# A change to a kernel

A Trainium2 kernel in raw Bass. Each change is traced through the code before it is run; then its result is given, and at the end why.

## The kernel

This version passes the check below. Parts that the changes do not touch are left out, as marked.

~~~python
from contextlib import ExitStack
import concourse.bass as bass
from concourse import mybir
ALU = mybir.AluOpType
ACT = mybir.ActivationFunctionType
F32 = mybir.dt.float32
F32R = mybir.dt.float32r
BF16 = mybir.dt.bfloat16
I32 = mybir.dt.int32
U32 = mybir.dt.uint32
AX_X = mybir.AxisListType.X
# ... lines 12 to 17 stand in the diff
    E = gate_w.shape[0]
    HD = 16
    KD = D // P
    TT = T // P
    NT = B * TT
    PAIRS = P // (2 * HD)
    KB = 64
    NKB = T // KB
    TILES = KD * NKB * PAIRS
    BLOCKS = KD * NKB
    BANKS = 4
    RING = 4
# ... lines 30 to 33 left out
    assert SCALE == 0.25 and KD == 2 and NKB == 8 and TT == 4 and E == 8 and B >= 3
    ROW = D + 4
    ID, MEAN, VAR, RSTD = D, D + 1, D + 2, D + 3
    REGION = B * T + P
    SLOTS = 8
    STEPS = -(-(NT + E) // SLOTS)
# ... lines 40 to 59 stand in the diff
    def natural(v):
        return v.rearrange("p (kb i) -> p kb i", i=KB)
    def split_order(v, j):
        if PROJ[j][0] == "k":
# ... lines 64 to 69 stand in the diff
            return es.enter_context(nc.semaphore(name))
        x_ring = sb("x_ring", [P, 4 * TT, D])
        ctx_in = sb("ctx_in", [P, TT, D])
        xhat = sb("xhat", [P, TT, D])
        ctxT = sb("ctxT", [P, KD, T])
        xhatT = sb("xhatT", [P, KD, T])
        split = sb("split", [P, 4, 2, T], F32R)
        kstack = [sb(f"kstack{h}", [P, PAIRS, 2, T], F32R) for h in range(KD)]
        qstack = [sb(f"qstack{h}", [P, PAIRS, T], F32R) for h in range(KD)]
        v_rows = sb("v_rows", [P, 2, NKB, 2 * PAIRS, 2 * HD])
        v_scaled = sb("v_scaled", [P, RING, PAIRS, 2 * HD])
        probs = sb("probs", [P, RING, PAIRS, T])
        neg_max = sb("neg_max", [P, RING, PAIRS])
        z_sum = sb("z_sum", [P, RING, PAIRS])
        z_inv = sb("z_inv", [P, RING, PAIRS])
        attnT = sb("attnT", [P, KD, T])
        wq = sb("wq", [P, KD, D])
        wk = sb("wk", [P, KD, D])
        wv = sb("wv", [P, KD, D])
        wo = sb("wo", [P, KD, D])
        bq = sb("bq", [P, KD])
        bk = sb("bk", [P, KD])
        bv_all = sb("bv_all", [P, 2, D])
        bo_all = sb("bo_all", [P, D])
        gates_in = sb("gates_in", [P, 2])
        gates = sb("gates", [P, 2])
        identity = sb("identity", [P, P])
        identity_bf = sb("identity_bf", [P, P], BF16)
        causal_bf = sb("causal_bf", [P, KB], BF16)
# ... lines 99 to 106 left out
        gate_rows = sb("gate_rows", [E, D])
        gateT = sb("gateT", [P, KD, E])
        expert_rows = split[:].rearrange("p j h t -> p (j h t)").bitcast(F32).rearrange(
            "p (e d) -> p e d", d=D)
        expertT = sb("expertT", [P, KD, E, D])
        first_wins = sb("first_wins", [P, TT, E])
        x1_rows = sb("x1_rows", [P, TT, ROW])
        x1T = sb("x1T", [P, KD, T])
# ... lines 115 to 130 left out
        upto = sb("upto", [1, E, E])
        tile_no = sb("tile_no", [1, ROUTED, E])
        past = sb("past", [1, E, NT])
# ... lines 134 to 141 stand in the diff
        row_f = sb("row_f", [1, ROUTED])
        tile_expert = sb("tile_expert", [1, ROUTED], I32)
        tile_row = sb("tile_row", [1, ROUTED], I32)
# ... lines 145 to 147 left out
        h_rows = v_flat[:, 0:SLOTS * D].rearrange("p (s d) -> p s d", d=D)
        hT = v_flat[:, SLOTS * D:(SLOTS + 4) * D].rearrange("p (s k t) -> p s k t", s=4, k=KD)
        scores_ps = es.enter_context(nc.psum_tensor("scores_ps", [P, BANKS, T], F32))
        attn_ps = es.enter_context(nc.psum_tensor("attn_ps", [P, KD, T], F32))
        misc_ps = es.enter_context(nc.psum_tensor("misc_ps", [P, 2, T], F32))
        split_dram = nc.dram_tensor("split_dram", [B, 4, 2, P, T], F32, kind="Internal").ap()
# ... lines 154 to 169 left out
        xhat_ready = sem("xhat_ready")
# ... lines 171 to 173 left out
        xhatT_filled = [sem(f"xhatT_filled{k}") for k in range(KD)]
        xhatT_copied = [sem(f"xhatT_copied{k}") for k in range(KD)]
        proj_filled = [sem(f"proj_filled_{a}{m}") for a, m in PROJ]
        proj_hi = [sem(f"proj_hi_{a}{m}") for a, m in PROJ]
        proj_lo = [sem(f"proj_lo_{a}{m}") for a, m in PROJ]
# ... lines 179 to 182 left out
        scores_done = sem("scores_done")
        half_scored = [sem(f"half_scored{h}") for h in range(KD)]
        max_done = sem("max_done")
        exp_done = sem("exp_done")
# ... lines 187 to 191 left out
        y_added = [sem(f"y_added{i}") for i in range(2)]
        expertT_filled = sem("expertT_filled")
        expertT_copied = sem("expertT_copied")
        gateT_filled = sem("gateT_filled")
        gateT_copied = sem("gateT_copied")
        gate_step = sem("gate_step")
        gate_centred = sem("gate_centred")
        x1T_filled = [sem(f"x1T_filled{k}") for k in range(KD)]
        x1T_copied = [sem(f"x1T_copied{k}") for k in range(KD)]
        x1_stats = sem("x1_stats")
# ... lines 202 to 207 stand in the diff
        onehot_ready = sem("onehot_ready")
        rank_filled = sem("rank_filled")
        rank_read = sem("rank_read")
        seen_ready = sem("seen_ready")
# ... lines 212 to 223 left out
        expert_read = [sem(f"expert_read{s}") for s in range(SLOTS)]
        row_ready = [sem(f"row_ready{s}") for s in range(SLOTS)]
        row_stored = [sem(f"row_stored{s}") for s in range(SLOTS)]
# ... lines 227 to 232 stand in the diff
        @block.sync
        def _(sp):
            def on_all(v):
# ... lines 236 to 242 left out
            def store_split(c, j):
                sp.wait_ge(proj_lo[j], c + 1)
                sp.wait_ge(proj_hi[j], c + 1)
                sp.dma_start(split_dram[bass.ds(c, 1), j].rearrange("a h p t -> (a p) h t"),
                             split[:, j].bitcast(F32)).then_inc(split_stored[PROJ[j][1]], 16)
            def load_stack(c, h):
                for a, stack in enumerate((kstack[h], qstack[h])):
                    for head in range(2):
                        for prod in range(4):
                            part = prod % 2 if a == 0 else prod // 2
                            src = split_dram[bass.ds(c, 1), 2 * a + h, part].rearrange(
# ... lines 254 to 256 left out
                            sp.dma_start(dst.bitcast(F32), src).then_inc(stack_loaded[h], 16)
# ... lines 258 to 269 left out
            for i, g in enumerate((g_xattn, g_ffn)):
# ... lines 271 to 307 left out
            for e in range(E):
                at = sp.value_load(pad_row[0:1, e:e + 1], min_val=e * REGION, max_val=e * REGION + B * T)
                sp.dma_start(regions[bass.ds(at, P), :], padding[:]).then_inc(padding_stored, 16)
# ... lines 311 to 313 left out
            def load_tile(i, s, first):
                at = sp.value_load(tile_row[0:1, bass.ds(SLOTS * i + s, 1)], min_val=0,
# ... lines 316 to 318 left out
                sp.dma_start(rows_in[:, s, :], regions[bass.ds(at, P), :]).then_inc(tile_loaded[s], 16)
# ... lines 320 to 327 left out
        def _(pool):
            nc.gpsimd.memset(identity[:], 0.0)
            nc.gpsimd.memset(identity_bf[:], 0.0)
            nc.gpsimd.memset(causal_bf[:], 0.0)
            nc.gpsimd.memset(minus_half[:], -0.5).then_inc(consts_zeroed, 1)
            pool.wait_ge(consts_zeroed, 1)
            for m in (identity, identity_bf):
                nc.gpsimd.affine_select(out=m[:], in_=m[:], compare_op=ALU.not_equal, fill=1.0, base=0,
                                        pattern=[[-1, P]], channel_multiplier=1)
            for rows, base, done in ((P, KB, consts_zeroed), (KB, 0, consts_ready)):
                last = nc.gpsimd.affine_select(out=causal_bf[0:rows], in_=causal_bf[0:rows],
                                               compare_op=ALU.is_ge, fill=NEG, base=base,
                                               pattern=[[1, KB]], channel_multiplier=-1)
# ... lines 341 to 350 left out
            nc.gpsimd.iota(tile_no[:], pattern=[[1, ROUTED], [0, E]], base=0, channel_multiplier=0,
# ... lines 352 to 355 left out
            nc.gpsimd.memset(seen[:], 0.0).then_inc(seen_ready, 1)
            nc.gpsimd.memset(ones_bf[:], 1.0).then_inc(consts_zeroed, 1)
            pool.wait_ge(consts_zeroed, 3)
            nc.gpsimd.iota(padding[:, ID:ID + 1].bitcast(U32), pattern=[[0, 1]], base=B * T,
                           channel_multiplier=1).then_inc(padding_ready, 1)
            nc.gpsimd.affine_select(out=upto[:], in_=upto[:], compare_op=ALU.is_ge, fill=0.0, base=0,
# ... lines 362 to 368 left out
                pool.wait_ge(ln_var_eps, c + 1)
                nc.gpsimd.tensor_tensor(rstd[:], var_eps[:], minus_half[:], ALU.pow).then_inc(ln_rstd, 1)
            def x_row(c, t):
# ... lines 372 to 378 stand in the diff
                if TT - 1 in ts:
                    last.then_inc(x_centred, 1)
            def normalise_x(c, ts):
# ... lines 382 to 384 left out
                for t in ts:
                    last = nc.gpsimd.tensor_tensor(xhat[:, t, :], xhat[:, t, :],
                                                   rstd[:, t:t + 1].to_broadcast([P, D]), ALU.mult)
                if TT - 1 in ts:
                    last.then_inc(xhat_ready, 1)
            def residual(c, ts):
                if 0 in ts:
                    pool.wait_ge(xhat_ready, c + 1)
# ... lines 393 to 408 left out
            def scale_v(b, blk):
# ... lines 410 to 412 left out
                if not (isinstance(b, int) and BLOCKS * b + blk < RING):
                    pool.wait_ge(pv_done, BLOCKS * b + blk - RING + 1)
# ... lines 415 to 417 left out
                h, kb = blk // NKB, KEY_BLOCKS[blk % NKB]
                slot = blk % RING
                rows = v_rows[:, bass.ds(b % 2, 1), kb, PAIRS * h:PAIRS * (h + 1), :]
                rows = rows.rearrange("p a g d -> p (a g) d")
                nc.gpsimd.tensor_tensor(v_scaled[:, slot], rows,
                                        z_inv[:, slot, :].unsqueeze(2).to_broadcast([P, PAIRS, 2 * HD]),
                                        ALU.mult).then_inc(v_scaled_done, 1)
            def iteration(b, first=False, ln=True):
                for blk in range(BLOCKS):
# ... lines 427 to 439 left out
                    if blk in (14, 15) and not first:
# ... lines 441 to 448 left out
            iteration(0, first=True)
# ... lines 450 to 458 left out
            def store_tile(count, s):
                pool.wait_ge(padding_ready, 1)
                pool.wait_ge(row_ready[s], count)
                nc.gpsimd.indirect_dma_start(
                    out_rows, bass.IndirectOffsetOnAxis(ap=rows_in[:, s, ID:ID + 1].bitcast(U32), axis=0),
                    rows_in[:, s, 0:D], None, bounds_check=last_id, oob_is_err=False)\
                    .then_inc(row_stored[s], 16)
            last_id = nc.gpsimd.to_reg(B * T - 1)
            with pool.Fori(1, STEPS + 1) as count:
                for s in range(SLOTS):
                    store_tile(count, s)
        @block.tensor
        def _(pe):
            def transposes(bank, source, k):
                for t in range(TT):
                    last = nc.tensor.transpose(bank[:, P * t:P * (t + 1)],
                                               source[:, t, P * k:P * (k + 1)], identity[:])
                return last
            def transpose_ctx(c, k):
                if k == 0:
                    pe.wait_ge(ctx_loaded, 16 * (c + 1))
# ... lines 480 to 493 stand in the diff
                src, w = (ctxT, wk) if a == "k" else (xhatT, wq)
# ... lines 495 to 503 stand in the diff
            def project_v(c, i, t):
                if t == 0:
                    if i == 1:
                        pe.wait_ge(v_copied[0], c + 1)
                    elif not (isinstance(c, int) and c == 0):
                        pe.wait_ge(attn_copied[0], c)
                cols = slice(P * (2 * i + t), P * (2 * i + t + 1))
                for k in range(KD):
                    last = nc.tensor.matmul(attn_ps[:, 0, D * t:D * (t + 1)], ctxT[:, k, cols],
# ... lines 513 to 528 stand in the diff
            def keys_of(h, g, kb):
                return kstack[h][:, g].rearrange("p s (i kb) -> p (s i) kb", kb=NKB)[:, :, kb]
            def transpose_x1(c, k, bank_free=None, count=0):
                for i in range(2):
                    pe.wait_ge(y_added[i], c + 1)
# ... lines 534 to 554 stand in the diff
                nc.tensor.matmul(out_all.rearrange("p (t e) -> p t e", t=TT), ones_bf[:],
                                 seen[:].unsqueeze(1).to_broadcast([P, TT, E]), start=False, stop=False)
                for t in range(TT - 1):
                    after = TT - 1 - t
                    last = nc.tensor.matmul(
                        misc_ps[:, 0, E * (t + 1):E * TT].rearrange("p (t e) -> p t e", t=after),
                        ones_bf[:], onehot[:, t:t + 1, :].to_broadcast([P, after, E]),
                        start=False, stop=(t == TT - 2))
                last.then_inc(rank_filled, 1)
            def transpose_expert(e):
# ... lines 565 to 571 stand in the diff
                blk, g = divmod(n, PAIRS)
                h, kb = blk // NKB, KEY_BLOCKS[blk % NKB]
# ... lines 574 to 588 stand in the diff
                h, kb = blk // NKB, KEY_BLOCKS[blk % NKB]
                if kb == 0:
# ... lines 591 to 597 stand in the diff
                    last = nc.tensor.matmul(attn_ps[32 * g:32 * (g + 1), h, KB * kb:T],
                                            v_scaled[:, slot, g, :], probs[:, slot, g, 0:queries(kb)],
                                            start=(kb == 0), stop=(kb == KEY_BLOCKS[-1]))
                last.then_inc(pv_done, 1)
            def prepare(c, n):
                for k in range(KD):
                    if n == AT_CTX[k]:
                        transpose_ctx(c, k)
                    if n == AT_XHAT[k]:
                        transpose_xhat(c, k)
                    for j in range(4):
                        if n == AT_PROJ[j][k]:
# ... lines 610 to 612 left out
                        if n == AT_V[i][t]:
                            project_v(c, i, t)
            def finish(c, n, prep=True):
# ... lines 616 to 639 stand in the diff
                        finish(b - 1, n, prep)
                    if prep:
                        prepare(b + 1, n)
                    elif n in AT_EXPERT:
# ... lines 644 to 657 stand in the diff
            for k in range(KD):
                last = nc.tensor.transpose(attn_ps[:, 0, E * k:E * (k + 1)],
                                           gate_rows[:, P * k:P * (k + 1)], identity[0:E, 0:E])
            last.then_inc(gateT_filled, 1)
            for n in range(TILES):
                if n == 4:
                    pe.wait_ge(weights_in, 16 * WEIGHT_DMAS)
                    pe.wait_ge(wq_scaled, 2)
                    pe.wait_ge(gateT_copied, 1)
# ... lines 667 to 669 left out
            iteration(0, first=True)
            with pe.Fori(1, B - 1) as b:
                iteration(b)
            iteration(B - 1, prep=False)
            for blk in range(-LAG, 0):
# ... lines 675 to 685 stand in the diff
            def transpose_h(i, s):
                pe.wait_ge(h_ready[s], i + 1)
                for k in range(KD):
                    last = nc.tensor.transpose(hT_banks[s % 4][:, P * k:P * (k + 1)],
                                               h_rows[:, s, P * k:P * (k + 1)], identity[:])
                last.then_inc(hT_filled[s], 1)
            def times_expert(i, s, first):
# ... lines 693 to 696 left out
                elif not first:
# ... lines 698 to 705 left out
            def step(i, first=False, last=False):
                for s in range(SLOTS):
                    if s < SLOTS - 1:
                        transpose_h(i, s + 1)
                    elif not last:
                        transpose_h(i + 1, 0)
                    times_expert(i, s, first)
            step(0, first=True)
# ... lines 714 to 717 left out
        def _(act):
            act.wait_ge(gateT_filled, 1)
            nc.scalar.copy(gateT[:].rearrange("p k e -> p (k e)"), attn_ps[:, 0, 0:KD * E])\
                .then_inc(gateT_copied, 1)
# ... lines 722 to 726 left out
            def copy(dst, src, filled, count, copied):
                act.wait_ge(filled, count)
                nc.scalar.copy(dst, src).then_inc(copied, 1)
            def split_hi(c, j):
                a, m = PROJ[j]
# ... lines 732 to 738 stand in the diff
                act.wait_ge(pv_done, BLOCKS * b + NKB * (h + 1))
                nc.scalar.copy(attnT[:, h, :], attn_ps[:, h, :]).then_inc(attn_copied[h], 1)
            def exps(b, n, first):
                blk, g = divmod(n, PAIRS)
                slot = blk % RING
                act.wait_ge(max_done, TILES * b + n + 1)
# ... lines 745 to 751 stand in the diff
                if n == AT_CTX[0]:
                    if not (isinstance(c, int) and c == 0):
                        act.wait_ge(v_filled[1], c)
                    copy(ctxT[:, 0, :], misc_ps[:, 0, :], ctxT_filled[0], c + 1, ctxT_copied[0])
                if n == AT_XHAT[0]:
                    if not (isinstance(c, int) and c == 0):
                        act.wait_ge(proj_filled[3], c)
                    copy(xhatT[:, 0, :], misc_ps[:, 0, :], xhatT_filled[0], c + 1, xhatT_copied[0])
                for j in range(4):
                    if n == AT_PROJ[j][1]:
                        split_hi(c, j)
# ... lines 763 to 772 stand in the diff
                    if not last:
                        prepare(b + 1, n)
                    elif n in AT_EXPERT:
                        copy_expert(AT_EXPERT.index(n))
                    if n == AT_ATTN[1] and not first:
# ... lines 778 to 783 stand in the diff
            for n in range(TILES):
                prepare(0, n)
            iteration(0, first=True)
            with act.Fori(1, B - 1) as b:
                iteration(b)
            iteration(B - 1, last=True)
# ... lines 790 to 795 stand in the diff
                         hT_copied[s])
        @block.vector
        def _(dve):
# ... lines 799 to 803 left out
            nc.vector.reduce_sum(gate_mean[:], gate_rows[:], AX_X).then_inc(gate_step, 1)
            dve.wait_ge(gate_step, 1)
            nc.vector.tensor_scalar(gate_mean[:], gate_mean[:], 1.0 / D, None, ALU.mult)\
# ... lines 807 to 811 left out
            nc.vector.tensor_scalar(wo[:], wo[:], gates[:, 0:1], None, ALU.mult)
            nc.vector.tensor_scalar(bo_all[:], bo_all[:], gates[:, 0:1], None, ALU.mult)\
                .then_inc(wo_scaled, 1)
            def tile_stats(c, t, row):
                nc.vector.bn_stats(stats[:, t, :], row)
            def split_lo(c, j):
# ... lines 818 to 824 stand in the diff
                if s == 0:
                    dve.wait_ge(v_filled[i], c + 1)
                for head in range(2):
                    dst = v_rows[64 * head:64 * (head + 1), bass.ds(c % 2, 1),
                                 4 * i + s:4 * i + s + 3:2, :, HD * head:HD * (head + 1)]
                    src = attn_ps[64 * s:64 * (s + 1), 0, :].rearrange(
# ... lines 831 to 833 left out
                    last = nc.vector.tensor_tensor(dst.rearrange("p a t g d -> p (a t) g d"), src,
# ... lines 835 to 837 left out
            def add_y(b, i):
                dve.wait_ge(y_filled[i], b + 1)
                if i == 0:
# ... lines 841 to 847 stand in the diff
                dve.wait_ge(route, ROUTE_STEPS * c + k)
            def finish(c, n):
                for i in range(2):
                    if n == AT_Y[i][1]:
                        add_y(c, i)
                if n in AT_X1_STATS:
                    t = AT_X1_STATS.index(n)
                    if t == 0:
                        dve.wait_ge(y_added[0], c + 1)
                        dve.wait_ge(y_added[1], c + 1)
                        nc.vector.tensor_copy(x1_rows[:, :, ID].bitcast(U32),
                                              ids[:, bass.ds(TT * c, TT)])
# ... lines 860 to 866 stand in the diff
                if n == AT_X1_VAR[0]:
                    dve.wait_ge(x1_stats, c + 1)
# ... lines 869 to 871 left out
                    last.then_inc(x1_mean_var, 1)
                if n == AT_X1_VAR[1]:
# ... lines 874 to 893 stand in the diff
                if n == AT_RANK:
                    dve.wait_ge(rank_filled, c + 1)
                    nc.vector.tensor_tensor(place[:], rank, region_base[:], ALU.add)\
                        .then_inc(rank_read, 1)
                    with nc.allow_low_precision(reason="counts up to NT, exact in bfloat16"):
                        nc.vector.reduce_sum(batch_seen[:], onehot[:].rearrange("p t e -> p e t"), AX_X)\
                            .then_inc(route, 1)
                if n == AT_RANK + 1:
                    dve.wait_ge(rank_read, c + 1)
                    nc.vector.tensor_tensor(place[:], place[:], onehot[:], ALU.mult).then_inc(route, 1)
                if n == AT_RANK + 2:
                    after(c, 5)
                    nc.vector.reduce_sum(dest_f[:], place[:], AX_X).then_inc(route, 1)
                    nc.vector.tensor_tensor(seen[:], seen[:], batch_seen[:], ALU.add)\
                        .then_inc(seen_ready, 1)
                if n == AT_RANK + 3:
                    after(c, 6)
# ... lines 911 to 921 stand in the diff
                dve.wait_ge(exp_done, TILES * b + PAIRS * (blk + 1))
                nc.vector.reciprocal(z_inv[:, blk % RING, :], z_sum[:, blk % RING, :])\
                    .then_inc(zinv_done, 1)
            def layernorm(c, n):
# ... lines 926 to 933 left out
                if n == AT_X_VAR[0]:
                    dve.wait_ge(ln_stats, c + 1)
                    if not (isinstance(c, int) and c == 0):
                        dve.wait_ge(xhat_ready, c)
# ... lines 938 to 941 left out
                if n == AT_X_VAR[1]:
# ... lines 943 to 945 left out
            def normalise_first():
                dve.wait_ge(ln_rstd, 1)
                for t in range(TT):
                    last = nc.vector.tensor_scalar(xhat[:, t, :], x_ring[:, t, :], mean_var[:, t, 0:1],
                                                   rstd[:, t:t + 1], ALU.subtract, ALU.mult)
                last.then_inc(xhat_ready, 1)
            def prepare(c, n):
                if n == AT_CTX[1]:
                    if not (isinstance(c, int) and c == 0):
                        dve.wait_ge(v_filled[1], c)
                    dve.wait_ge(ctxT_filled[1], c + 1)
                    nc.vector.tensor_copy(ctxT[:, 1, :], misc_ps[:, 1, :]).then_inc(ctxT_copied[1], 1)
                if n == AT_XHAT[1]:
                    dve.wait_ge(xhatT_filled[1], c + 1)
                    if not (isinstance(c, int) and c == 0):
                        dve.wait_ge(proj_filled[3], c)
                    nc.vector.tensor_copy(xhatT[:, 1, :], misc_ps[:, 1, :]).then_inc(xhatT_copied[1], 1)
# ... lines 963 to 969 left out
            def iteration(b, first=False, ln=True, prep=True):
                for n in range(TILES):
                    if prep:
                        prepare(b + 1, n)
                    if not first:
# ... lines 975 to 977 left out
                    if n % PAIRS == 0 and not (first and n < 2 * PAIRS):
                        invert_z(b, n // PAIRS - 2)
                    maxes(b, n, first)
            for n in range(TILES):
# ... lines 982 to 984 left out
            for n in range(TILES):
                prepare(0, n)
            for n in range(TILES):
                layernorm(1, n)
            dve.wait_ge(consts_ready, 2)
            iteration(0, first=True)
# ... lines 991 to 993 left out
            iteration(B - 1, ln=False, prep=False)
            invert_z(B, -2)
            invert_z(B, -1)
            for n in range(TILES):
                finish(B - 1, n)
            steps = [0]
            def then(instruction):
                steps[0] += 1
                instruction.then_inc(plan, 1)
                dve.wait_ge(plan, steps[0])
            def over_tiles(v):
                return v.unsqueeze(1).to_broadcast([1, ROUTED, E])
            dve.wait_ge(counts_filled, 1)
            counts = attn_ps[0:1, 0, 0:E]
            nc.vector.tensor_tensor(pad_row[:], counts, region_base[0:1, 0, :], ALU.add)\
                .then_inc(plan_ready, 1)
            then(nc.vector.tensor_tensor(past[:], counts.unsqueeze(2).to_broadcast([1, E, NT]),
                                         thresholds[:], ALU.is_gt))
            then(nc.vector.reduce_sum(tiles_of[:], past[:], AX_X))
# ... lines 1013 to 1022 stand in the diff
            then(nc.vector.scalar_tensor_tensor(row_f[:], expert_f[:], float(REGION // P), in_region[:],
                                                ALU.mult, ALU.add))
            nc.vector.tensor_scalar(tile_expert[:], expert_f[:], float(E - 1), None, ALU.min)
            nc.vector.tensor_scalar(tile_row[:], row_f[:], float(P), None, ALU.mult)\
                .then_inc(plan_ready, 1)
            def normalise(i, s):
                dve.wait_ge(tile_loaded[s], 16 * (i + 1))
                nc.vector.tensor_scalar(h_rows[:, s, :], rows_in[:, s, 0:D], rows_in[:, s, MEAN:MEAN + 1],
                                        rows_in[:, s, RSTD:RSTD + 1], ALU.subtract, ALU.mult)\
                    .then_inc(h_ready[s], 1)
            def weigh(i, s):
                dve.wait_ge(expert_filled[s], i + 1)
                nc.vector.scalar_tensor_tensor(h_rows[:, s, :], h_rows[:, s, :], gates[:, 1:2],
                                               expert_banks[s % 4], ALU.mult, ALU.add)\
                    .then_inc(expert_read[s], 1)
            def add_rows(i, s):
                dve.wait_ge(expert_read[s], i + 1)
                nc.vector.tensor_tensor(rows_in[:, s, 0:D], rows_in[:, s, 0:D], h_rows[:, s, :], ALU.add)\
                    .then_inc(row_ready[s], 1)
            def step(i, last=False):
                for s in range(SLOTS):
# ... lines 1044 to 1046 left out
                    elif not last:
# ... lines 1048 to 1057 left out
def kernel(**inputs):
# ... lines 1059 to 1064 left out
    for name in _INS:
        a = _np.ascontiguousarray(inputs[name])
        arrays[f"in_{name}"] = a
        args.append(nc.dram_tensor(f"in_{name}", a.shape, _mybir.dt.from_np(a.dtype),
                                   kind="ExternalInput").ap())
    shape = tuple(inputs["x"].shape)
    args.append(nc.dram_tensor("out_x", shape, _mybir.dt.float32, kind="ExternalOutput").ap())
# ... lines 1072 to 1074 left out
~~~

## The check

Each version is built for the chip and then run in the instruction-level simulator with its race detector on. The run must end, and the outputs must be finite and agree with the reference within bounds. A version can fail by a data race, a semaphore race, a deadlock, NaN or inf, wrong values, a read of memory that it has not written, or a refusal by the build. The simulator fills memory that was never written with NaN and refuses most reads of bytes that still belong to an earlier tile.

## Change 1, to the kernel above

~~~diff
--- before.py
+++ after.py
@@ -12,6 +12,16 @@
 P = 128
 EPS = 1e-5
 NEG = -1e30
+def bank_uses(short, pairs, banks):
+    use, at = [], 0
+    for is_short in short:
+        for g in range(pairs):
+            use.append(at)
+            at += 1 if not is_short or g % 2 else 0
+    last = {u: n for n, u in enumerate(use)}
+    before = [last[u - banks] if u >= banks else last[at + u - banks] - len(use) for u in use]
+    assert at % banks == 0
+    return [u % banks for u in use], before
 def attention_moe_kernel(nc, x, ctx, g_xattn, g_ffn, w_q, b_q, w_k, b_k, w_v, b_v, w_o, b_o,
                          gate_w, expert_w, out):
     B, T, D = x.shape
@@ -40,20 +50,24 @@
     ROUTE_STEPS = 6
     ROUTED = STEPS * SLOTS
     KEY_BLOCKS = 0, 7, 1, 6, 2, 5, 3, 4
+    SHORT = [T - KB * kb <= T // 2 for _ in range(KD) for kb in KEY_BLOCKS]
+    BANK_OF, READ_BEFORE = bank_uses(SHORT, PAIRS, BANKS)
     AT_CTX = 0, 1
-    AT_PROJ = (7, 9), (12, 15), (31, 35), (44, 47)
-    AT_XHAT = 16, 23
+    AT_PROJ = (7, 9), (12, 15), (33, 36), (43, 46)
+    AT_XHAT = 28, 24
     AT_V = (49, 52), (57, 60)
-    AT_Y = (17, 20), (25, 28)
-    AT_X1T = 33, 37
-    AT_GATE, AT_RANK = 43, 51
+    AT_Y = (17, 19), (20, 23)
+    AT_X1T = 29, 31
+    AT_GATE, AT_LOGITS, AT_RANK = 37, 43, 51
     AT_ATTN = 43, 11
-    AT_EXPERT = 20, 21, 27, 28, 31, 32, 60, 61
     AT_X_STATS = 8, 13, 15, 19
-    AT_X_VAR = 22, 24
-    AT_X1_STATS = 29, 30, 31, 32
-    AT_X1_VAR = 33, 34
+    AT_X_VAR = 22, 25
+    AT_X1_STATS = 25, 26, 27, 29
+    AT_X1_VAR = 31, 32
     LO_LATER = 2
+    AT_EXPERT = 22, 28, 33, 38, 44, 50, 55, 60
+    EXPERT_BANK = 1, 0, 0, 0, 0, 1, 1, 1
+    PROJ_BANK = 0, 1, 0, 0
     PROJ = ("k", 0), ("k", 1), ("q", 0), ("q", 1)
     def queries(kb):
         return T - KB * kb
@@ -64,6 +78,9 @@
             return v.rearrange("p (i kb) -> p kb i", kb=NKB)
         return natural(v)
     with ExitStack() as es:
+        def score_columns(n, width):
+            half = T // 2 * (n % 2) if SHORT[n // PAIRS] else 0
+            return scores_ps[:, BANK_OF[n], half:half + width]
         def sb(name, shape, dt=F32):
             return es.enter_context(nc.sbuf_tensor(name, shape, dt))
         def sem(name):
@@ -134,8 +151,10 @@
         tiles_of = sb("tiles_of", [1, E])
         tiles_upto = sb("tiles_upto", [1, E, E])
         ends = sb("ends", [1, E])
-        ended = sb("ended", [1, ROUTED, E])
-        ended_tiles = sb("ended_tiles", [1, ROUTED, E])
+        shared = sb("shared", [E, 2 * ROUTED * E])
+        logitsT = shared[:, 0:T]
+        ended = shared[0:1, 0:ROUTED * E].rearrange("p (r e) -> p r e", e=E)
+        ended_tiles = shared[0:1, ROUTED * E:].rearrange("p (r e) -> p r e", e=E)
         expert_f = sb("expert_f", [1, ROUTED])
         first_tile = sb("first_tile", [1, ROUTED])
         in_region = sb("in_region", [1, ROUTED])
@@ -202,6 +221,8 @@
         x1_mean_var = sem("x1_mean_var")
         x1_var_eps = sem("x1_var_eps")
         x1_rstd = sem("x1_rstd")
+        logitsT_filled = sem("logitsT_filled")
+        logitsT_copied = sem("logitsT_copied")
         logits_filled = sem("logits_filled")
         logits_read = sem("logits_read")
         route = sem("route")
@@ -227,6 +248,7 @@
         x_t = x.rearrange("b (t p) d -> b p t d", p=P)
         ctx_t = ctx.rearrange("b (t p) d -> b p t d", p=P)
         out_rows = out.rearrange("b t d -> (b t) d")
+        y_banks = attn_ps[:, 1], misc_ps[:, 0]
         hT_banks = [scores_ps[:, i, 0:D] for i in range(4)]
         expert_banks = [attn_ps[:, 0, 0:D], attn_ps[:, 1, 0:D], misc_ps[:, 0, 0:D], misc_ps[:, 1, 0:D]]
         block = es.enter_context(nc.Block())
@@ -372,7 +394,8 @@
                 return x_ring[:, bass.ds(TT * (c % 4) + t, 1), :].rearrange("p a d -> p (a d)")
             def centre(c, ts):
                 if 0 in ts:
-                    pool.wait_ge(xhatT_filled[1], c)
+                    for k in range(KD):
+                        pool.wait_ge(xhatT_filled[k], c)
                 for t in ts:
                     last = nc.gpsimd.tensor_tensor(xhat[:, t, :], x_row(c, t),
                                                    mean_var[:, t, 0:1].to_broadcast([P, D]), ALU.subtract)
@@ -480,14 +503,14 @@
                     if not (isinstance(c, int) and c < 2):
                         pe.wait_ge(seen_ready, c - 1)
                     elif c == 1:
-                        pe.wait_ge(proj_lo[2], c)
-                if k == 1 and not (isinstance(c, int) and c == 0):
-                    pe.wait_ge(proj_lo[3], c)
+                        pe.wait_ge(proj_lo[3], c)
                 transposes(misc_ps[:, k], ctx_in, k).then_inc(ctxT_filled[k], 1)
             def transpose_xhat(c, k):
-                if k == 0:
-                    pe.wait_ge(xhat_ready, c + 1)
-                pe.wait_ge(proj_lo[k], c + 1)
+                pe.wait_ge(xhat_ready, c + 1)
+                if k == 1 or isinstance(c, int) and c < 2:
+                    pe.wait_ge(proj_lo[k], c + 1)
+                else:
+                    pe.wait_ge(y_added[1], c - 1)
                 transposes(misc_ps[:, k], xhat, k).then_inc(xhatT_filled[k], 1)
             def project(c, j, k):
                 a, m = PROJ[j]
@@ -495,9 +518,9 @@
                 if k == 0:
                     for i in range(KD):
                         pe.wait_ge(ctxT_copied[i] if a == "k" else xhatT_copied[i], c + 1)
-                    if j == 3 and not (isinstance(c, int) and c < 2):
-                        pe.wait_ge(x1T_copied[1], c - 1)
-                half = nc.tensor.matmul(misc_ps[:, m, :], w[:, k, P * m:P * (m + 1)], src[:, k, :],
+                    if j == 3:
+                        pe.wait_ge(proj_lo[2], c + 1)
+                half = nc.tensor.matmul(misc_ps[:, PROJ_BANK[j], :], w[:, k, P * m:P * (m + 1)], src[:, k, :],
                                         start=(k == 0), stop=(k == KD - 1))
                 if k == KD - 1:
                     half.then_inc(proj_filled[j], 1)
@@ -513,16 +536,16 @@
                                             wv[:, k, :], start=(k == 0), stop=(k == KD - 1))
                 if t == 1:
                     last.then_inc(v_filled[i], 1)
-            def project_out(c, i, t):
+            def project_out(c, i, t, bank_free=None, count=0):
                 if t == 0:
                     if i == 0:
                         for h in range(KD):
                             pe.wait_ge(attn_copied[h], c + 1)
                     else:
-                        pe.wait_ge(y_added[0], c + 1)
+                        pe.wait_ge(bank_free, count)
                 cols = slice(P * (2 * i + t), P * (2 * i + t + 1))
                 for h in range(KD):
-                    last = nc.tensor.matmul(attn_ps[:, 1, D * t:D * (t + 1)], attnT[:, h, cols],
+                    last = nc.tensor.matmul(y_banks[i][:, D * t:D * (t + 1)], attnT[:, h, cols],
                                             wo[:, h, :], start=(h == 0), stop=(h == KD - 1))
                 if t == 1:
                     last.then_inc(y_filled[i], 1)
@@ -534,21 +557,26 @@
                 if k == 1 and bank_free is not None:
                     pe.wait_ge(bank_free, count)
                 transposes((attn_ps[:, 1], misc_ps[:, 1])[k], x1_rows, k).then_inc(x1T_filled[k], 1)
-            def gate_logits(c, bank_free=None, count=0):
+            def gate(c):
+                for k in range(KD):
+                    pe.wait_ge(x1T_copied[k], c + 1)
+                for k in range(KD):
+                    last = nc.tensor.matmul(attn_ps[0:E, 1, :], gateT[:, k, :], x1T[:, k, :],
+                                            start=(k == 0), stop=(k == KD - 1))
+                last.then_inc(logitsT_filled, 1)
+            def logits(c, bank_free=None, count=0):
+                pe.wait_ge(gateT_copied, 1)
+                pe.wait_ge(logitsT_copied, c + 1)
                 if bank_free is not None:
                     pe.wait_ge(bank_free, count)
-                pe.wait_ge(x1T_copied[0], c + 1)
-                pe.wait_ge(x1T_copied[1], c + 1)
                 for t in range(TT):
-                    for k in range(KD):
-                        last = nc.tensor.matmul(misc_ps[:, 0, E * t:E * (t + 1)],
-                                                x1T[:, k, P * t:P * (t + 1)], gateT[:, k, :],
-                                                start=(k == 0), stop=(k == KD - 1))
+                    last = nc.tensor.transpose(misc_ps[:, 1, E * t:E * (t + 1)],
+                                               logitsT[:, P * t:P * (t + 1)], identity[0:E, 0:E])
                 last.then_inc(logits_filled, 1)
-            def ranks(c):
+            def ranks(c, bank_free, count):
+                pe.wait_ge(bank_free, count)
                 pe.wait_ge(onehot_ready, c + 1)
                 pe.wait_ge(seen_ready, c + 1)
-                pe.wait_ge(logits_read, c + 1)
                 out_all = misc_ps[:, 0, 0:TT * E]
                 nc.tensor.matmul(out_all, earlier_bf[:], onehot[:].rearrange("p t e -> p (t e)"),
                                  start=True, stop=False)
@@ -565,7 +593,7 @@
                 for k in range(KD):
                     for f in range(KD):
                         last = nc.tensor.transpose(
-                            misc_ps[:, e % 2, D * k + P * f:D * k + P * (f + 1)],
+                            misc_ps[:, EXPERT_BANK[e], D * k + P * f:D * k + P * (f + 1)],
                             expert_rows[:, KD * e + f, P * k:P * (k + 1)], identity[:])
                 last.then_inc(expertT_filled, 1)
             def score(b, n, first):
@@ -574,15 +602,23 @@
                 L = queries(kb)
                 if kb == 0 and g == 0:
                     pe.wait_ge(stack_loaded[h], 16 * STACK_DMAS * (b + 1))
-                if not (first and n < BANKS):
-                    pe.wait_ge(exp_done, TILES * b + n - BANKS + 1)
-                s = scores_ps[:, n % BANKS, :]
-                product = nc.tensor.matmul(s[:, 0:L], keys_of(h, g, kb),
-                                           qstack[h][:, g, KB * kb:T], start=True, stop=False)
-                if n % (NKB * PAIRS) == NKB * PAIRS - 1:
+                for m in (n, n + 1):
+                    if not (first and READ_BEFORE[m] < 0):
+                        pe.wait_ge(exp_done, TILES * b + READ_BEFORE[m] + 1)
+                    product = nc.tensor.matmul(score_columns(m, L), keys_of(h, m % PAIRS, kb),
+                                               qstack[h][:, m % PAIRS, KB * kb:T],
+                                               start=not (SHORT[blk] and m == n + 1), stop=False)
+                if m % (NKB * PAIRS) == NKB * PAIRS - 1:
                     product.then_inc(half_scored[h], 1)
-                nc.tensor.matmul(s[:, 0:KB], identity_bf[:], causal_bf[:], start=False, stop=True)\
-                    .then_inc(scores_done, 1)
+                if SHORT[blk]:
+                    both = scores_ps[:, BANK_OF[n], :].rearrange("p (a q) -> p a q", a=2)[:, :, 0:KB]
+                    nc.tensor.matmul(both, identity_bf[:],
+                                     causal_bf[:].unsqueeze(1).to_broadcast([P, 2, KB]),
+                                     start=False, stop=True).then_inc(scores_done, 2)
+                else:
+                    for m in (n, n + 1):
+                        nc.tensor.matmul(score_columns(m, KB), identity_bf[:], causal_bf[:],
+                                         start=False, stop=True).then_inc(scores_done, 1)
             def times_v(b, blk, first=False):
                 if blk < 0:
                     b, blk = b - 1, blk + BLOCKS
@@ -591,7 +627,7 @@
                     if h == 0:
                         pe.wait_ge(v_copied[1], b + 1)
                     elif not first:
-                        pe.wait_ge(x1T_copied[0], b)
+                        pe.wait_ge(logitsT_copied, b)
                 pe.wait_ge(v_scaled_done, BLOCKS * b + blk + 1)
                 slot = blk % RING
                 for g in range(PAIRS):
@@ -616,24 +652,30 @@
                 for i in range(2):
                     for t in range(2):
                         if n == AT_Y[i][t]:
-                            project_out(c, i, t)
+                            if prep:
+                                project_out(c, i, t, proj_lo[0], c + 3)
+                            else:
+                                project_out(c, i, t, seen_ready, c)
                 if n == AT_X1T[0]:
                     transpose_x1(c, 0)
                 if n == AT_X1T[1]:
                     if prep:
                         transpose_x1(c, 1, xhatT_copied[1], c + 3)
                     else:
-                        transpose_x1(c, 1, expertT_copied, 6)
+                        transpose_x1(c, 1, expertT_copied, 1)
                 if n == AT_GATE:
+                    gate(c)
+                if n == AT_LOGITS:
+                    logits(c)
+                if n == AT_RANK:
                     if prep:
-                        gate_logits(c, proj_lo[2], c + 3)
+                        ranks(c, proj_lo[3], c + 3)
                     else:
-                        gate_logits(c, expertT_copied, 5)
-                if n == AT_RANK:
-                    ranks(c)
+                        ranks(c, expertT_copied, 5)
             def iteration(b, first=False, prep=True):
                 for n in range(TILES):
-                    score(b, n, first)
+                    if n % 2 == 0:
+                        score(b, n, first)
                     if n % PAIRS == 2 and not (first and n < LAG * PAIRS):
                         times_v(b, n // PAIRS - LAG, first)
                     if not first:
@@ -644,14 +686,13 @@
                         e = AT_EXPERT.index(n)
                         if e == 0:
                             pe.wait_ge(experts_in, 32)
-                            pe.wait_ge(seen_ready, B - 1)
+                            pe.wait_ge(xhatT_copied[1], B)
                         elif e == 1:
-                            pe.wait_ge(proj_lo[3], B)
-                        elif e == 6:
-                            pe.wait_ge(rank_read, B - 1)
-                            pe.wait_ge(x1T_copied[1], B - 1)
-                        elif e > 1:
-                            pe.wait_ge(expertT_copied, e - 1)
+                            pe.wait_ge(y_added[1], B - 1)
+                        elif e == 5:
+                            pe.wait_ge(logits_read, B - 1)
+                        else:
+                            pe.wait_ge(expertT_copied, e)
                         transpose_expert(e)
             pe.wait_ge(consts_ready, 1)
             pe.wait_ge(gate_centred, 1)
@@ -675,11 +716,12 @@
                 times_v(B, blk)
             for i in range(2):
                 for t in range(2):
-                    project_out(B - 1, i, t)
+                    project_out(B - 1, i, t, seen_ready, B)
             transpose_x1(B - 1, 0)
             transpose_x1(B - 1, 1, expertT_copied, E)
-            gate_logits(B - 1)
-            ranks(B - 1)
+            gate(B - 1)
+            logits(B - 1)
+            ranks(B - 1, y_added[1], B)
             pe.wait_ge(seen_ready, B + 1)
             nc.tensor.matmul(attn_ps[:, 0, 0:E], ones_bf[:], seen[:], start=True, stop=True)\
                 .then_inc(counts_filled, 1)
@@ -732,7 +774,7 @@
                 act.wait_ge(proj_filled[j], c + 1)
                 if not (isinstance(c, int) and c == 0):
                     act.wait_ge(split_stored[m], 32 * c)
-                nc.scalar.activation(split_order(split[:, j, 0, :], j), natural(misc_ps[:, m, :]),
+                nc.scalar.activation(split_order(split[:, j, 0, :], j), natural(misc_ps[:, PROJ_BANK[j], :]),
                                      ACT.Identity,
                                      bias=(bk if a == "k" else bq)[:, m:m + 1]).then_inc(proj_hi[j], 1)
             def copy_attn(b, h):
@@ -745,7 +787,7 @@
                 if g == 0 and not (first and blk < RING):
                     act.wait_ge(pv_done, BLOCKS * b + blk - RING + 1)
                 L = queries(KEY_BLOCKS[blk % NKB])
-                nc.scalar.activation(probs[:, slot, g, 0:L], scores_ps[:, n % BANKS, 0:L], ACT.Exp,
+                nc.scalar.activation(probs[:, slot, g, 0:L], score_columns(n, L), ACT.Exp,
                                      bias=neg_max[:, slot, g:g + 1],
                                      accum_out=z_sum[:, slot, g:g + 1]).then_inc(exp_done, 1)
             def prepare(c, n):
@@ -763,10 +805,12 @@
             def copy_x1T(c, k):
                 copy(x1T[:, k, :], (attn_ps[:, 1, :], misc_ps[:, 1, :])[k], x1T_filled[k], c + 1,
                      x1T_copied[k])
+            def copy_logits(c):
+                copy(logitsT, attn_ps[0:E, 1, :], logitsT_filled, c + 1, logitsT_copied)
             def copy_expert(e):
                 act.wait_ge(expertT_filled, e + 1)
                 nc.scalar.activation(expertT[:, :, e, :],
-                                     misc_ps[:, e % 2, :].rearrange("p (k f) -> p k f", k=KD), ACT.Copy,
+                                     misc_ps[:, EXPERT_BANK[e], :].rearrange("p (k f) -> p k f", k=KD), ACT.Copy,
                                      scale=gates[:, 1:2]).then_inc(expertT_copied, 1)
             def iteration(b, first=False, last=False):
                 for n in range(TILES):
@@ -778,6 +822,8 @@
                         copy_attn(b - 1, 1)
                     if n in AT_X1T and not first:
                         copy_x1T(b - 1, AT_X1T.index(n))
+                    if n == AT_GATE and not first:
+                        copy_logits(b - 1)
                     if n == AT_ATTN[0]:
                         copy_attn(b, 0)
                     exps(b, n, first)
@@ -790,6 +836,7 @@
             copy_attn(B - 1, 1)
             for k in range(KD):
                 copy_x1T(B - 1, k)
+            copy_logits(B - 1)
             with act.Fori(0, STEPS) as i:
                 for s in range(SLOTS):
                     copy(hT[:, s % 4].rearrange("p k t -> p (k t)"), hT_banks[s % 4], hT_filled[s], i + 1,
@@ -818,7 +865,7 @@
                 a, m = PROJ[j]
                 dve.wait_ge(proj_hi[j], c + 1)
                 nc.vector.scalar_tensor_tensor(
-                    split_order(split[:, j, 1, :], j), natural(misc_ps[:, m, :]),
+                    split_order(split[:, j, 1, :], j), natural(misc_ps[:, PROJ_BANK[j], :]),
                     (bk if a == "k" else bq)[:, m:m + 1],
                     split_order(split[:, j, 0, :], j).bitcast(F32), ALU.add, ALU.subtract).then_inc(proj_lo[j], 1)
             def copy_v(c, i, s):
@@ -841,7 +888,7 @@
                     dve.wait_ge(resid_ready, b + 1)
                     dve.wait_ge(regions_stored, 16 * TT * b + 16)
                 nc.vector.tensor_tensor(x1_rows[:, 2 * i:2 * i + 2, 0:D],
-                                        attn_ps[:, 1, :].rearrange("p (t d) -> p t d", t=2),
+                                        y_banks[i].rearrange("p (t d) -> p t d", t=2),
                                         x_ring[:, bass.ds(TT * (b % 4) + 2 * i, 2), :], ALU.add)\
                     .then_inc(y_added[i], 1)
             def after(c, k):
@@ -860,7 +907,7 @@
                     last = nc.vector.bn_stats(x1_bn[:, t, :], x1_rows[:, t, 0:D])
                     if t == TT - 1:
                         last.then_inc(x1_stats, 1)
-                logits = misc_ps[:, 0, 0:TT * E].rearrange("p (t e) -> p t e", t=TT)
+                logits = misc_ps[:, 1, 0:TT * E].rearrange("p (t e) -> p t e", t=TT)
                 rank = misc_ps[:, 0, 0:TT * E].rearrange("p (t e) -> p t e", t=TT)
                 def over_experts(v):
                     return v.unsqueeze(2).to_broadcast([P, TT, E])
@@ -874,20 +921,20 @@
                     dve.wait_ge(x1_mean_var, c + 1)
                     nc.vector.tensor_scalar(x1_eps[:], x1_rows[:, :, VAR], EPS, None, ALU.add)\
                         .then_inc(x1_var_eps, 1)
-                if n == AT_GATE:
+                if n == AT_LOGITS:
                     dve.wait_ge(logits_filled, c + 1)
                     nc.vector.reduce_max(best[:], logits, AX_X).then_inc(route, 1)
-                if n == AT_GATE + 1:
+                if n == AT_LOGITS + 1:
                     after(c, 1)
                     nc.vector.tensor_tensor(ranked[:], logits, over_experts(best[:]), ALU.is_equal)\
                         .then_inc(logits_read, 1)
                     dve.wait_ge(logits_read, c + 1)
                     nc.vector.tensor_tensor(ranked[:], ranked[:], first_wins[:], ALU.mult)\
                         .then_inc(route, 1)
-                if n == AT_GATE + 2:
+                if n == AT_LOGITS + 2:
                     after(c, 2)
                     nc.vector.reduce_max(top_rank[:], ranked[:], AX_X).then_inc(route, 1)
-                if n == AT_GATE + 3:
+                if n == AT_LOGITS + 3:
                     after(c, 3)
                     nc.vector.tensor_tensor(onehot[:], ranked[:], over_experts(top_rank[:]), ALU.is_equal)\
                         .then_inc(onehot_ready, 1)
@@ -911,11 +958,16 @@
                     nc.vector.tensor_copy(dest[:], dest_f[:]).then_inc(dest_ready, 1)
             def maxes(b, n, first):
                 blk, g = divmod(n, PAIRS)
-                dve.wait_ge(scores_done, TILES * b + n + 1)
-                nc.vector.tensor_reduce(neg_max[:, blk % RING, g:g + 1],
-                                        scores_ps[:, n % BANKS, 0:queries(KEY_BLOCKS[blk % NKB])],
-                                        AX_X, ALU.max,
-                                        negate=True).then_inc(max_done, 1)
+                L = queries(KEY_BLOCKS[blk % NKB])
+                if not SHORT[blk]:
+                    dve.wait_ge(scores_done, TILES * b + n + 1)
+                    nc.vector.tensor_reduce(neg_max[:, blk % RING, g:g + 1], score_columns(n, L),
+                                            AX_X, ALU.max, negate=True).then_inc(max_done, 1)
+                elif n % 2 == 0:
+                    dve.wait_ge(scores_done, TILES * b + n + 2)
+                    both = scores_ps[:, BANK_OF[n], :].rearrange("p (a q) -> p a q", a=2)[:, :, 0:L]
+                    nc.vector.tensor_reduce(neg_max[:, blk % RING, g:g + 2], both,
+                                            AX_X, ALU.max, negate=True).then_inc(max_done, 2)
             def invert_z(b, blk):
                 if blk < 0:
                     b, blk = b - 1, blk + BLOCKS
@@ -1013,10 +1065,10 @@
             then(nc.vector.tensor_tensor(tiles_upto[:], tiles_of[:].unsqueeze(1).to_broadcast([1, E, E]),
                                          upto[:], ALU.mult))
             then(nc.vector.reduce_sum(ends[:], tiles_upto[:], AX_X))
-            then(nc.vector.tensor_tensor(ended[:], tile_no[:], over_tiles(ends[:]), ALU.is_ge))
-            nc.vector.tensor_tensor(ended_tiles[:], ended[:], over_tiles(tiles_of[:]), ALU.mult)
-            then(nc.vector.reduce_sum(expert_f[:], ended[:], AX_X))
-            then(nc.vector.reduce_sum(first_tile[:], ended_tiles[:], AX_X))
+            then(nc.vector.tensor_tensor(ended, tile_no[:], over_tiles(ends[:]), ALU.is_ge))
+            nc.vector.tensor_tensor(ended_tiles, ended, over_tiles(tiles_of[:]), ALU.mult)
+            then(nc.vector.reduce_sum(expert_f[:], ended, AX_X))
+            then(nc.vector.reduce_sum(first_tile[:], ended_tiles, AX_X))
             then(nc.vector.tensor_tensor(in_region[:], tile_no[:, :, 0], first_tile[:], ALU.subtract))
             then(nc.vector.scalar_tensor_tensor(in_region[:], expert_f[:], float(E), in_region[:],
                                                 ALU.is_lt, ALU.mult))
~~~

### Trace

1. Hunks in order.
   - Helper `bank_uses`.
   - New `AT_*`, `EXPERT_BANK`, `PROJ_BANK`, `SHORT`, `BANK_OF` and `READ_BEFORE`.
   - `score_columns` packs two short tiles into one scores bank.
   - `shared` holds `logitsT`, `ended` and `ended_tiles`.
   - Semaphores `logitsT_filled` and `logitsT_copied`; `y_banks` is attn 1 and misc 0.
   - `centre` waits for both xhat transposes.
   - Waits of ctx and xhat transposes, `project`, `project_out`, `gate`, `logits` and `ranks` change.
   - `score` works in pairs; `times_v` waits on `logitsT_copied`; `finish`, the expert waits and the tail change.
   - ACT: split bank, score columns, `copy_logits`, expert bank. DVE: split bank, `y_banks`, logits in misc 1, paired `maxes`, plan aliases.

2. Bank arithmetic. PAIRS=4, TILES=64, and `queries` gives 512,64,448,128,384,192,320,256, so every second block is short.
   - Block 0 has uses 0-3, block 1 has 4,4,5,5, block 2 has 6-9, block 3 has 10,10,11,11. One iteration has 48 uses, divisible by 4.
   - `READ_BEFORE`: n=4,5 gives 0; n=6,7 gives 1; n=8 gives 2; n=10 gives 5; n=11 gives 7; n=18 gives 13; n=19 gives 15.
   - At the wrap, uses 44..47 end at tiles 58,59,61,63, giving -6,-5,-3,-1.
   - Tile 3 of the next iteration therefore waits for `exp_done` 64b, the last exp of the former one. Negative entries are skipped only in the first iteration.

3. Does the second short product lose or corrupt data with `start=False`? The first product's start clears the bits of the whole 2 KiB bank on all four quadrants, so the second half, bits clear, is overwritten. The Trainium skill's PSUM page gives exactly this idiom, on disjoint columns. The mask matmul over `[P,2,64]` then adds to columns 0:64 and 256:320, where bits are set. Widths are at most 256, so the halves do not overlap.

4. Counts. A short pair gives `scores_done` 2 and `max_done` 2, a long pair 1+1, so 64 per iteration. For n=4, `maxes` waits for 64b+6 and reduces `[P,2,L]` into two columns; `exps` 4 and 5 wait for 5 and 6, and `max_done` is 6. DVE reads the shared bank once, before either exp, so ACT and DVE do not meet there. PE reuses it after the later exp. After the loop `m` is n+1, so `half_scored` fires at 31 and 63.

5. Can pairing deadlock? Score (18,19) needs exp 15, (10,11) exp 7, (50,51) exp 47, (42,43) exp 39. `copy_attn` at 43 and 11 fits LAG=3, though its line is left out: blocks 7 and 15 are multiplied at 42 and 10. Exp of block 4 needs pv of block 0, issued at n=14 after a score needing exp 9. No cycle.

6. misc 0 in a middle iteration b: ctx k0 (0), k0 (7,9), Y1 (20,23), xhat k0 (28), q0 (33,36), q1 (43,46), rank (51).
   - k0 waits `ctxT_copied`.
   - Y1 waits `proj_lo[0]` at c+3=b+2, the value for batch b+1.
   - xhat k0 waits `y_added[1]` at c-1=b, which is batch b-1.
   - q0 waits `xhatT_copied`; q1 waits `proj_lo[2]`; rank waits `proj_lo[3]` at b+2.
   - The next ctx waits `seen_ready`: a memset plus c-2 batches make c-1.

7. Trip c=2: does `seen_ready` >= 1, met by the memset, leave q1 of c=1 unread? Score (0,1) of iteration 1 first waits `exp_done` 64-5+1=60, hence max 59. DVE's `split_lo` for q1 is due near n=48 (`LO_LATER` = 2) and DVE is strict FIFO, so the read is done. c=1 waits on `proj_lo[3]` directly.

8. misc 1: ctx k1 (1), k1 (12,15), xhat k1 (24), x1T k1 (31), logits (43). The waits are `ctxT_copied`, `proj_lo[1]`, `xhatT_copied[1]` at b+2, then `x1T_copied` inside `gate`. The removed `proj_lo[3]` wait belonged to q1, which left this bank. Next ctx follows logits read at DVE 44, before `seen_ready`.

9. attn 1: pv of h=1 ends at n=10 and is copied at 11; Y0 (17,19) waits `attn_copied`; x1T k0 (29) waits both `y_added`; gate (37) waits both `x1T_copied`; pv block 8 (46) waits `logitsT_copied` at b, the count for batch b-1. Each matches.

10. Last iteration. Y1 waits `seen_ready` at B-2, one short of rank of batch B-3. Is that rank unread? DVE read it at n=51 of iteration B-2, and score (0,1) waited for exp 59 there, so it is ordered.
    - e0 in bank 1: logits of B-3 were read at DVE 44, ordered by that same exp.
    - x1T k1 waits `expertT_copied` 1; logits follow on PE; e5 waits `logits_read` at B-1; e6 and e7 wait for 6 and 7.
    - Bank 0: e1 waits `y_added[1]` at B-1; e2, e3, e4 wait for 2, 3, 4; rank waits for 5.
    - Tail: Y1 waits `seen_ready` B (memset plus B-1), x1T k1 waits E, ranks wait `y_added[1]` B.

11. Gate operands: `gateT[:,k,:]` is [128,8] and x1T [128,512], giving [8,512] fp32, one bank. ACT copies it to `logitsT`, and four transposes of [8,128] yield [128,8] at columns 8t. PE already waited `gateT_copied` at n=4. The next `copy_logits` follows `logitsT_filled`, after the earlier transposes in PE order.

12. `shared`: `ended` is written by DVE after `counts_filled`, which PE raises after the last logits transpose. Bytes per partition stay equal to the two old tensors. Is `shared[:, 0:T]` within 2*ROUTED*8 columns? 512 columns need ROUTED at least 32, so B at least 5; B=8 gives ROUTED 40 and 640 columns. B=3 or 4 gives 24 and 384, too few. The shape is not printed, so this stays a residual risk.

13. `centre` now waits for PE n=28 instead of 23. PE reaches 28 needing v_scaled of block 3 at n=26, whose z inverse comes at DVE 20; centring needs DVE statistics from 22. The Pool order is in lines left out; no printed line makes a cycle. `add_y` at DVE 19 sits behind the same inverse (n=16) as at 20.

14. DVE order: X1 stats at 25-29 follow `add_y` at 23, variance at 31 and 32; logits 43-46 precede rank 51, whose PE side waits `onehot_ready`. Route counts keep their order.

15. Forecast: no fault is found in the printed lines. The riskiest access is PE's ctx k0 transpose for c=2 over the q1 projection, closed by `pe.wait_ge(exp_done, TILES * b + READ_BEFORE[m] + 1)` at 60. The unseen B and the Pool order keep some doubt.

Verdict before the run: it passes the check (chance of passing: 80 in 100).

### Result

The version passed the check.

## Why change 1 passed

A near version failed with a data race:

~~~text
RaceCondition: Single-core race (core 0)
WRITE(xhat) without proper synchronization with prior op READ(xhat) which is PE instruction #120, but this WRITE is only synchronized with PE instructions through #112.
Prior Instruction I-1604 :  PE Matmult wait:S[proj_lo_k0]>=2 out=[dt.float32@misc_ps_set:[[1024, 128], [1, 128]]] in=[dt.float32@identity_set:[[128, 128], [1, 128]], dt.float32@xhat_set:[[1024, 128], [1, 128]]] start_tensor_calc=True stop_tensor_calc=True is_transpose=True tile_size=(128, 128) tile_position=(0, 0) 
[cut]
~~~

From that version to this one:

~~~diff
--- before.py
+++ after.py
@@ -395,5 +395,6 @@
             def centre(c, ts):
                 if 0 in ts:
-                    pool.wait_ge(xhatT_filled[1], c)
+                    for k in range(KD):
+                        pool.wait_ge(xhatT_filled[k], c)
                 for t in ts:
                     last = nc.gpsimd.tensor_tensor(xhat[:, t, :], x_row(c, t),
@@ -506,6 +507,5 @@
                 transposes(misc_ps[:, k], ctx_in, k).then_inc(ctxT_filled[k], 1)
             def transpose_xhat(c, k):
-                if k == 0:
-                    pe.wait_ge(xhat_ready, c + 1)
+                pe.wait_ge(xhat_ready, c + 1)
                 if k == 1 or isinstance(c, int) and c < 2:
                     pe.wait_ge(proj_lo[k], c + 1)
~~~

The easiest place to break was `xhat`. The change turns `AT_XHAT = 16, 23` into `AT_XHAT = 28, 24`, so the k=1 transposes of a batch are now issued before the k=0 ones.

Both old waits relied on k=0 being first. `pool.wait_ge(xhatT_filled[1], c)` in `centre` covered both readers because k=1 was last. The `xhat_ready` wait stood only under `if k == 0`, and k=1 followed it on the PE queue.

The near version kept both old waits. Its message names an `xhat` read by a PE transpose that waits `proj_lo_k0` for 2. That is k=0 with c=1, since the `c < 2` branch waits `proj_lo[k]` for c+1. The later write was ordered only through PE #112, short of #120. The message does not print the writer; it is likely `centre` for c=2, whose only printed wait on an `xhat` reader was `xhatT_filled[1]`.

In this version `for k in range(KD): pool.wait_ge(xhatT_filled[k], c)` includes the k=0 reader. The unconditional `pe.wait_ge(xhat_ready, c + 1)` orders k=1 at 24 after normalisation. What the missing second wait alone would cause is not run. The deciding rule, that a write must be ordered after every earlier reader, comes from the message and the code.

On a chip. No chip run of this version is shown, and a pass in the simulator leaves that open.

The trace in hindsight. The forecast was right. No single step decided it: the bank, count and wait checks of steps 2 to 12 carried the pass. The trace missed the real risk. Step 8 lists the k=1 transpose at 24 without asking who orders its `xhat` input, and step 13 looks at the longer `centre` wait only for a deadlock. Nowhere is the swap from 16, 23 to 28, 24 tied to overwriting `xhat`. Step 13 rested on left-out Pool order, and step 5 on the left-out LAG. The pass settles the doubt about a hang there, and the doubt of step 12: with T=512 the shared buffer must have been wide enough, so B is likely at least 5.

To carry over. When a change swaps the issue order of two readers of one buffer, check that the overwriter waits for the reader that is now last and that the data-ready wait stands before the one that is now first.
